# A change to a kernel

A Trainium2 kernel in raw Bass. Each change is traced through the code before it is run; then its result is given, and at the end why.

## The inputs

The reference program's inputs, by name, type and shape:

~~~text
x: float32 [8, 2048, 64]
adj: int32 [2048, 2048]
L0_gnn_W: float32 [64, 64]
L0_gnn_a: float32 [128, 2048]
L1_gnn_Wh: float32 [4, 64, 64]
L1_gnn_bh: float32 [4, 64]
L1_gnn_Wo: float32 [64, 256]
L1_gnn_bo: float32 [64]
L1_gnn_gamma: float32 [64]
L1_gnn_beta: float32 [64]
L2_gnn_weight: float32 [64, 64]
L2_gnn_a: float32 [128, 1]
L3_gnn_W: float32 [64, 64]
L3_gnn_a: float32 [128]
~~~

## The kernel

This version passes the check below. Parts that the changes do not touch are left out, as marked.

~~~python
import concourse.bass as bass
from concourse import mybir
from contextlib import ExitStack
F32 = mybir.dt.float32
F32R = mybir.dt.float32r
BF16 = mybir.dt.bfloat16
I32 = mybir.dt.int32
ALU = mybir.AluOpType
ACT = mybir.ActivationFunctionType
X_AXIS = mybir.AxisListType.X
B, N, D = 8, 2048, 64
P = 128
NB = N // P
H = 4
BANK = 512
NC = N // BANK
HALF = N // 2
MASKED = -1.0e30
EMPTY = -1.0e29
EPS = 1e-5
UNITS = 7
GAT2, ADD1, ADD2 = H, H + 1, H + 2
# ... lines 23 to 33 stand in the diff
        self.unit, self.t, self.hn, self.k = unit, t, hn, k
        self.gat = unit <= GAT2
        self.odd, self.pair, self.place = k % 2 == 1, k // 2, k % NB
class Segment:
    def __init__(self, order, carried, ahead, tasks):
        self.first = AHEAD if carried else 0
        self.rows, self.tasks = [], {}
        self.blocks = sum(2 for pair in order if pair)
        k = n_gat = n_add = act_tiles = dve_tiles = 0
        if ahead:
            order = order + pairs_of(GAT2, 2)[:AHEAD // 2]
        for pair in order:
# ... lines 46 to 48 left out
            unit, hn, first = pair
            for t in (first, first + 1):
                row = Row(unit, t, hn, k)
                row.slot = k % RING
                row.nth = n_gat if row.gat else n_add
                row.copier, row.count = [], []
                for q in range(NC):
                    by_dve = q >= 2 if row.gat else q >= 1
                    row.copier.append("dve" if by_dve else "act")
                    row.count.append(dve_tiles if by_dve else act_tiles)
                    dve_tiles, act_tiles = dve_tiles + by_dve, act_tiles + (not by_dve)
# ... lines 60 to 67 stand in the diff
        self.pairs = self.blocks // 2
        self.act_tiles = sum(r.copier.count("act") for r in own)
        self.dve_tiles = sum(r.copier.count("dve") for r in own)
# ... lines 71 to 77 stand in the diff
        return self.rows[step] if 0 <= step < len(self.rows) else None
# ... lines 79 to 95 stand in the diff
    return [(unit, hn, t) for t in range(0, NB, 2)]
def at(order, unit, t):
    rows = [(pair[0], pair[2] + r) if pair else None for pair in order for r in range(2 if pair else 1)]
# ... lines 99 to 106 stand in the diff
            tasks += [(first, "proj", u + 1, g), (first + 1, "low", u + 1, g), (first + 2, "hn", u + 1, g)]
    tasks += next_head(NB * (H - 1))
    end = NB * H
# ... lines 110 to 115 stand in the diff
        at_g = first + 7 + 4 * g
        tasks += [(at_g, "proj", 0, g), (at_g + 1, "low", 0, g), (at_g + 2, "hn", 0, g)]
    return tasks
def loop_order():
    heads = [pair for u, hn in ((0, 1), (1, 2), (2, 1), (3, 2)) for pair in pairs_of(u, hn)]
    first, second = pairs_of(ADD1, 0), pairs_of(ADD2, 0)
    turns_about = [pair for both in zip(first, heads[8:16]) for pair in both]
    return pairs_of(GAT2, 2) + heads[0:8] + turns_about + heads[16:24] + second[0:1] + heads[24:28] + second[1:2] \
        + heads[28:32] + second[2:8]
def main_loop():
    order = loop_order()
# ... lines 127 to 138 stand in the diff
            at_g = firsts[g]
            tasks += [(at_g, "proj", unit, g), (at_g + 1, "low", unit, g), (at_g + 2, "hn", unit, g)]
    tasks += next_head(80)
    last = at(order, H - 1, NB - 1)
    tasks += [(last + 1, "proj", GAT2, 0), (last + 2, "low", GAT2, 0), (last + 5, "hn", GAT2, 0)]
    tasks += [(last + 9, "proj", GAT2, 1), (last + 10, "low", GAT2, 1), (last + 11, "hn", GAT2, 1)]
    return Segment(order, True, True, tasks)
def epilogue():
    order = pairs_of(GAT2, 2) + [None] * END_GAP + pairs_of(ADD1, 0) + [None] * END_GAP + pairs_of(ADD2, 1)
    tasks = []
    a1, a2 = NB + END_GAP, 2 * (NB + END_GAP)
# ... lines 150 to 172 stand in the diff
    drain_link(dve)
    nc.vector.tensor_reduce(sums, x, axis=X_AXIS, op=ALU.add)
    drain_link(dve)
    nc.vector.scalar_tensor_tensor(out=x, in0=spread(sums, groups), scalar=-1.0 / D, in1=x,
                                   op0=ALU.mult, op1=ALU.add)
def variance(nc, dve, x, sq, var, var_ready):
    drain_link(dve)
    nc.vector.tensor_tensor(sq, x, x, ALU.mult)
# ... lines 181 to 183 left out
    nc.vector.tensor_scalar(var, var, 1.0 / D, EPS, ALU.mult, ALU.add).then_inc(var_ready, 1)
def spread(v, groups):
    return v.unsqueeze(2).to_broadcast([P, groups, D])
def gated_sum_layer(nc, x, xt, adj, w, at, x1, mask, ident, half_power, shut_by, out_sem):
    BD = B * D
# ... lines 189 to 191 left out
    ACCS = 5
    HALVES = 3
    KEPT = 5
    ctx = ExitStack()
    with ctx:
        def sb(name, shape, dt):
            return ctx.enter_context(nc.sbuf_tensor(name, shape, dt))
        def ps(name):
            return ctx.enter_context(nc.psum_tensor(name, [P, BANK], F32))
        def sem(name):
            return ctx.enter_context(nc.semaphore(name))
        with nc.sbuf_tensor("xtp", [P, PAIRS, N + 1], F32) as xtp:
# ... lines 204 to 210 left out
        hn = sb("hn", [P, NB, BD], F32)
# ... lines 212 to 217 left out
        xb = sb("xb0", [P, 2, BD], F32)
# ... lines 219 to 227 left out
        xt_in = [sem(f"xt_in{c}") for c in range(NC)]
# ... lines 229 to 256 left out
        xn = x.rearrange("b (k p) d -> p k b d", p=P)
# ... lines 258 to 261 left out
        def _(sp):
            def load_block(k):
                sp.dma_start(by_batch(xb[:, k % 2, :]), xn[:, k]).then_inc(blk_in[k % 2], 16)
# ... lines 265 to 268 left out
            for c in range(NC):
                for pair in range(PAIRS):
                    start, end = max(1, c * BANK), (c + 1) * BANK
                    sp.dma_start(xtp[:, pair, 1 + start:1 + end], xt[pair, :, start:end]).then_inc(xt_in[c], 16)
# ... lines 273 to 280 left out
            for n in range(NB + 2):
# ... lines 282 to 284 left out
                if n >= 2:
                    t = t1[:, (n - 2) % KEPT, :]
                    sp.wait_ge(x1_ready, n - 1)
                    sp.dma_start(x1n[:, n - 2, 0:B], by_batch(t)).then_inc(stored[(n - 2) % KEPT], 16)
                    sp.dma_start(x1n[:, n - 2, B], t[:, 0:D]).then_inc(stored[(n - 2) % KEPT], 16)
# ... lines 290 to 292 left out
        def _(pool):
# ... lines 294 to 298 left out
            nc.gpsimd.memset(ident[:], 0.0).then_inc(id_ready, 1)
# ... lines 300 to 303 left out
            for k in range(NB):
                pool.wait_ge(hn_copied, k + 1)
                drain_link(pool)
                nc.gpsimd.tensor_tensor(hsum[:], hsum[:], hn[:, k, :], ALU.add).then_inc(added, 1)
            def weigh_own(i):
# ... lines 309 to 311 left out
                a1 = ab[:, i % 2, 0:D].unsqueeze(1).to_broadcast([P, B, D])
# ... lines 313 to 317 left out
            def scale(i):
# ... lines 319 to 322 left out
                nc.gpsimd.tensor_tensor(by_batch(t1[:, i % KEPT, :]), by_batch(t1[:, i % KEPT, :]), spread(rstd, B),
                                        ALU.mult).then_inc(x1_ready, 1)
# ... lines 325 to 335 left out
        def _(pe):
            pe.wait_ge(w_in, 32)
            pe.wait_ge(id_ready, 5)
            def gather_first(j):
                pe.wait_ge(first_ready, j + 1)
                pe.wait_ge(parts_ready, j + 1)
                for i in range(JOUTER):
                    for part in range(2):
                        last = nc.tensor.matmul(acc[i][:], first[:, j % 2, i * P:(i + 1) * P],
                                                parts[:, part, j, :], start=(j == 0 and part == 0),
                                                stop=(j == NB - 1 and part == 1))
                    if j == NB - 1:
                        last.then_inc(acc_ready, 1)
                if j < NB - 1:
                    last.then_inc(first_used, 1)
            for k in range(NB):
# ... lines 352 to 355 left out
                for pair in range(PAIRS):
                    last = nc.tensor.matmul(ph[:, pair * P:(pair + 1) * P],
                                            xtp[:, pair, 1 + k * P:1 + (k + 1) * P], w2[:],
                                            start=True, stop=True)
                last.then_inc(h_ready, 1)
                if k >= 1:
                    pe.wait_ge(parts_ready, k)
                for pair in range(PAIRS):
                    last = nc.tensor.matmul(pshift[:, pair * P:(pair + 1) * P],
                                            xtp[:, pair, k * P:(k + 1) * P], w2[:],
                                            start=True, stop=True)
                last.then_inc(hs_ready, 1)
# ... lines 368 to 372 left out
            for i in range(JOUTER, NB):
# ... lines 374 to 376 left out
                for j in range(NB):
                    for part in range(2):
                        last = nc.tensor.matmul(acc[i % ACCS][:], column[:, i % 2, j, :],
                                                parts[:, part, j, :], start=(j == 0 and part == 0),
                                                stop=(j == NB - 1 and part == 1))
                last.then_inc(acc_ready, 1)
        @block.scalar
        def _(act):
# ... lines 385 to 387 left out
            def widen_column(i):
                if i >= JOUTER + 2:
                    act.wait_ge(acc_ready, i - 1)
                nc.scalar.copy(column[:, i % 2], mask[:, :, i * P:(i + 1) * P]).then_inc(column_ready, 1)
# ... lines 392 to 394 left out
            for k in range(NB):
                act.wait_ge(h_ready, k + 1)
                nc.scalar.copy(hn[:, k, :], ph[:]).then_inc(hn_copied, 1)
                act.wait_ge(hs_ready, k + 1)
                nc.scalar.copy(parts[:, 0, k, :], pshift[:]).then_inc(high_ready, 1)
# ... lines 400 to 402 left out
                nc.scalar.copy(first[:, k % 2, :], mask[:, k, 0:BANK]).then_inc(first_ready, 1)
# ... lines 404 to 407 left out
            nc.scalar.copy(hsum[:], psum[:]).then_inc(sum_copied, 1)
# ... lines 409 to 418 left out
        def _(dve):
# ... lines 420 to 429 left out
            def gate(i):
                t = t1[:, i % KEPT, :]
                a2 = ab[:, i % 2, D:2 * D].unsqueeze(1).to_broadcast([P, B, D])
                dve.wait_ge(acc_ready, i + 1)
                dve.wait_ge(left_ready, i + 1)
                nc.vector.tensor_tensor(by_batch(t2[:]), by_batch(acc[i % ACCS][:]), a2, ALU.mult).then_inc(acc_read, 1)
# ... lines 436 to 447 left out
            def subtract_mean(i):
# ... lines 449 to 452 left out
                nc.vector.scalar_tensor_tensor(out=by_batch(t), in0=spread(sums[:], B), scalar=-1.0 / D, in1=by_batch(t),
                                               op0=ALU.mult, op1=ALU.add).then_inc(centered, 1)
            def take_variance(i):
# ... lines 456 to 461 left out
                nc.vector.tensor_scalar(var, var, 1.0 / D, EPS, ALU.mult, ALU.add).then_inc(var_ready, 1)
# ... lines 463 to 481 left out
def attention_layers(nc, x1, out, whd, bh, wod, bo, gamma, beta, w2, a2, w3, a3,
                     mask, ident, half_power, shut_by):
    ctx = ExitStack()
    with ctx:
        def sb(name, shape, dt):
            return ctx.enter_context(nc.sbuf_tensor(name, shape, dt))
        def sem(name):
            return ctx.enter_context(nc.semaphore(name))
        xin = sb("xin", [P, 2, CH, D], F32)
        xb = sb("xb", [P, NB, D], F32)
        xz = sb("xz", [P, N], F32)
        xt = xz[0:D, :]
# ... lines 494 to 496 left out
        zt = sb("zt", [P, H, NB // 2, P], F32)
        ha = [sb(f"ha{i}", [P, N], F32R) for i in range(2)]
        hb = [sb(f"hb{i}", [P, N], F32R) for i in range(2)]
        hn = [sb(f"hn{i}", [P, NB, D], F32) for i in range(3)]
        rows = sb("rows", [P, RING, N], F32)
        sr = sb("sr", [P, N], F32)
        pt = sb("pt", [P, NB, SLOTS, P], F32)
        ot = sb("ot", [P, P], F32)
        ob = sb("ob", [P, 2, D], F32)
# ... lines 506 to 514 left out
        hc = sb("hc", [P, BANK], F32)
        bhs = sb("bhs", [P, H], F32)
        bos = sb("bos", [P, D], F32)
        gam = sb("gam", [P, D], F32)
        bet = sb("bet", [P, D], F32)
        st = sb("st", [P, 3, NB], F32)
        ls = sb("ls", [P, 2, NB], F32)
        rt = sb("rt", [P, NB], F32)
# ... lines 523 to 531 stand in the diff
        xb_in = sem("xb_in")
        x_done = sem("x_done")
        x_out = sem("x_out")
        x_ready = sem("x_ready")
# ... lines 536 to 556 left out
        pt_act = sem("pt_act")
        pt_dve = sem("pt_dve")
        pv_ready = sem("pv_ready")
        ot_ready = sem("ot_ready")
        back_ready = sem("back_ready")
        back_copied = sem("back_copied")
# ... lines 563 to 576 left out
        def _(sp):
# ... lines 578 to 590 left out
            ):
                sp.dma_start(tile, src).then_inc(const_in, 16)
# ... lines 593 to 596 left out
            def wait(count):
                sp.wait_ge(count.sem, count.n)
# ... lines 599 to 606 left out
            def load_chunk(src, c):
                read_c.n += 1
                wait(read_c)
                sp.dma_start(xin[:, c % 2], src[:, c * CH:(c + 1) * CH, :]).then_inc(xin_in[c % 2], 16)
            def follow(segment, src):
                for _, name, unit, g in segment.sequence():
                    if name == "low":
                        mirror_halves(unit, g)
                    elif name == "xn" and g < 2 and src is not None:
                        load_chunk(src, g + 2)
            src = x1[0].rearrange("(k p) d -> p k d", p=P)
            for c in range(2):
                sp.dma_start(xin[:, c], src[:, c * CH:(c + 1) * CH, :]).then_inc(xin_in[c], 16)
            sp.dma_start(xb[:], src).then_inc(xb_in, 16)
            for c in range(2, NC):
                load_chunk(src, c)
            for g in range(2):
                mirror_halves(0, g)
            src = x1[1].rearrange("(k p) d -> p k d", p=P)
            for c in range(2):
                load_chunk(src, c)
            follow(PROLOGUE, src)
            for b in range(B - 1):
# ... lines 630 to 636 stand in the diff
                    done_c.n += 1
                    wait(done_c)
                    sp.dma_start(dst[:, blocks, :], xb[:, blocks, :]).then_inc(x_out, 16)
                sent_c.n += 16 * NC
# ... lines 641 to 643 left out
            dst = out[B - 1].rearrange("(k p) d -> p k d", p=P)
            for c in range(NC):
                blocks = slice(c * CH, (c + 1) * CH)
                sp.wait_ge(x_done, (B - 1) * NC + c + 1)
                sp.dma_start(dst[:, blocks, :], xb[:, blocks, :]).then_inc(x_out, 16)
            sp.wait_ge(x_out, B * 16 * NC)
            for c in range(2):
                sp.wait_ge(xin_in[c], 16 * (2 * B + 2))
            sp.wait_ge(halves_in, 128 * ((H + 1) * B + 1))
        @block.gpsimd
        def _(pool):
# ... lines 655 to 658 left out
            sr_c = Count(sr_ready)
            tr_c = Count(tr_ready)
            mr_c = Count(mr_ready)
            def wait(count, n=None):
                pool.wait_ge(count.sem, count.n if n is None else n)
            def run_task(name, unit, c):
                blocks = slice(c * CH, (c + 1) * CH)
                yc, xbc, rstd = y[:, blocks, :], xb[:, blocks, :], st[:, 2, blocks]
                if name in ("lb", "ld", "rb"):
                    norms.n += 1
                    wait(norms)
                    nc.gpsimd.tensor_tensor(rstd, st[:, 1, blocks], half_power[:, 0:CH], ALU.pow)
                    drain_link(pool)
                if name == "lb":
                    nc.gpsimd.tensor_tensor(yc, yc, spread(rstd, CH), ALU.mult)
                    drain_link(pool)
                    nc.gpsimd.tensor_tensor(yc, yc, each(gam), ALU.mult)
                    drain_link(pool)
                    nc.gpsimd.tensor_tensor(yc, yc, each(bet), ALU.add)
                    if c == 0:
                        xb_c.n += 16
                        wait(xb_c)
                    drain_link(pool)
                    nc.gpsimd.tensor_tensor(xbc, xbc, yc, ALU.add).then_inc(mid_ready, 1)
                elif name in ("ld", "rb"):
                    nc.gpsimd.tensor_tensor(xbc, xbc, spread(rstd, CH), ALU.mult)\
                      .then_inc(x_done if unit == ADD2 else x_ready, 1)
                elif name == "r":
                    sr_c.n += 1
            def each(v):
                return v[:].unsqueeze(1).to_broadcast([P, CH, D])
            def mask_row(row):
                if row.t == 0:
                    wait(sr_c)
# ... lines 693 to 696 left out
                wait(tr_c, tr_c.n + NC * (row.slot_user + 1))
                masked = nc.gpsimd.tensor_tensor(rows[:, row.slot, :], sr[:], mask[:, row.t, :], ALU.add)
                if row.unit == ADD2:
                    drain_link(pool)
                    own = rows[:, row.slot, row.t * P:(row.t + 1) * P]
                    masked = nc.gpsimd.tensor_tensor(own, own, shut[:], ALU.add)
                masked.then_inc(mr_ready, 1)
            def finish(row):
                p, unit = row.pair, row.unit
# ... lines 706 to 712 stand in the diff
                dst = y[:, row.t - 1:row.t + 1, :]
                scales = rc[:, row.place - 1:row.place + 1].unsqueeze(2).to_broadcast([P, 2, D])
                drain_link(pool)
                wait(rc_c, rc_c.n + p + 1)
                if not row.gat:
                    nc.gpsimd.tensor_tensor(dst, ob[:], scales, ALU.mult).then_inc(out_done, 1)
                    return
                nc.gpsimd.tensor_tensor(dst, ob[:], scales, ALU.mult)
# ... lines 721 to 740 left out
        def _(pe):
            xin_c = [Count(xin_in[c]) for c in range(2)]
            xr_c = Count(x_ready)
            xn_c = Count(xn_ready)
            xt_c = Count(xt_ready)
            hc_c = Count(hc_ready)
            halves_c = Count(halves_in)
            hn_c = Count(hn_ready)
            lr_c = Count(lr_ready)
            sr_c = Count(sr_ready)
            read_c = Count(scores_read)
            exp_c = Count(exp_ready)
            copied = {"act": Count(pt_act), "dve": Count(pt_dve)}
            back_c = Count(back_copied)
# ... lines 755 to 792 stand in the diff
                    heads = H if unit == GAT2 else 1
                    for q in range(CH):
                        own = slice(q * P, (q + 1) * P)
                        for u in range(heads):
                            for side in range(2):
                                part = slice(side * D, (side + 1) * D)
                                if unit == GAT2:
                                    weights, moving = wo[part, u, :], zt[part, u, CH * c + q, :]
                                else:
                                    first = (2 * c + side) * BANK + q * P
                                    weights, moving = wh[:, unit, :], xt[:, first:first + P]
# ... lines 804 to 837 stand in the diff
                    wait(halves_c)
                for half in range(2):
                    if row.k:
                        wait(read_c, read_c.n + 2 * (row.k - 1) + half + 1)
                    for c in range(half * NC // 2, (half + 1) * NC // 2):
                        cols = slice(c * BANK, (c + 1) * BANK)
                        moving = ha[i][:, cols]
                        nc.tensor.matmul(pss[:, cols], ha[i][:, rows_t], moving, start=True, stop=False)
# ... lines 846 to 860 stand in the diff
                    turned = rcw[:]
# ... lines 862 to 870 stand in the diff
                    wait_copy(row, q)
                if half == 0 and (row.pair or ot_c.n):
                    wait(ot_c, ot_c.n + row.pair)
                for r in range(half * NB // 2, (half + 1) * NB // 2):
                    for side in range(2):
                        last = nc.tensor.matmul(
                            po[side * D:(side + 1) * D, 0:P], hn[row.hn][:, r, :], pt[:, r, first + side, :],
                            start=(r == 0), stop=(r == NB - 1))
# ... lines 879 to 886 stand in the diff
                        dot_products(row)
                    for task in segment.tasks.get(s, ()):
                        run_task(*task)
                    if row and row.t == 0:
                        wait(hn_c)
                    if turned:
                        wait(exp_c, exp_c.n + turned.k + 1)
# ... lines 894 to 916 left out
        def _(act):
            xn_c = Count(xn_psum)
            xt_c = Count(xt_psum)
            proj_c = Count(proj_psum)
            hc_c = Count(hc_ready)
            low_c = Count(low_ready)
            hn_c = Count(hn_psum)
            right_c = Count(right_psum)
            sr_c = Count(sr_ready)
# ... lines 926 to 928 left out
            pv_c = Count(pv_ready)
            back_c = Count(back_ready)
            out_c = Count(out_done)
            def wait(count, n=None):
                act.wait_ge(count.sem, count.n if n is None else n)
# ... lines 934 to 942 stand in the diff
                elif name == "xt":
                    next_of(xt_c)
                    nc.scalar.copy(xc, px[0:D, :]).then_inc(xt_ready, 1)
                elif name == "proj":
                    i = PROJ[unit]
                    if low_c.n:
                        wait(low_c)
                    low_c.n += 1
                    next_of(proj_c)
                    nc.scalar.copy(hc[:], px[:]).then_inc(hc_ready, 1)
                    next_of(hc_c)
                    nc.scalar.copy(own_columns(ha[i], slice(0, D), unit, c, 0), by_block(hc[0:D, :]))
                    nc.scalar.copy(own_columns(hb[i], slice(D, P), unit, c, 1), by_block(hc[D:P, :]))\
                      .then_inc(high_ready, 1)
                elif name == "hn":
                    next_of(hn_c)
                    both = hn[hn_of(unit)][:, 2 * CH * c:2 * CH * (c + 1), :]
                    both = both.rearrange("p (k s) d -> p k s d" if unit == GAT2 else "p (s k) d -> p k s d", s=2)
                    nc.scalar.copy(both,
                                   px[:].rearrange("p (k s d) -> p k s d", s=2, d=D)).then_inc(hn_ready, 1)
                elif name == "h":
                    next_of(hn_c)
                    lr_c.n += 1
                    pair = px[:, 0:CH * (D + 2)].rearrange("p (k d) -> p k d", d=D + 2)
                    nc.scalar.mul(ls[:, unit - ADD1, blocks].unsqueeze(2), pair[:, :, D:D + 1], 1.0 - SLOPES[unit])
                    nc.scalar.copy(rt[:, blocks].unsqueeze(2), pair[:, :, D + 1:D + 2]).then_inc(lr_ready, 1)
                    nc.scalar.copy(hn[hn_of(unit)][:, blocks, :], pair[:, :, 0:D]).then_inc(hn_ready, 1)
                elif name == "r":
# ... lines 971 to 979 stand in the diff
                if row.pair >= 2 or pv_c.n:
# ... lines 981 to 999 stand in the diff
                if row.t == 0 and half == 0:
                    wait(lr_c)
                    wait(sr_c)
                wait(read_c, read_c.n + 2 * (row.k - 1) + half + 1)
                nc.scalar.activation(pss[:, cols], sr[:, cols], ACT.Relu, scale=(1.0 - slope) / slope,
# ... lines 1005 to 1012 stand in the diff
                    for task in segment.tasks.get(s, ()):
                        run_task(*task)
                    copy_tile(turned, 0)
                    copy_tile(turned, 1)
# ... lines 1017 to 1039 left out
        def _(dve):
# ... lines 1041 to 1043 left out
            lift_c = Count(lift_ready)
            mr_c = Count(mr_ready)
            tr_c = Count(tr_ready)
            pv_c = Count(pv_ready)
            out_c = Count(out_done)
# ... lines 1049 to 1054 stand in the diff
                count.n += 1
                wait(count)
            def run_task(name, unit, c):
                cols = slice(c * BANK, (c + 1) * BANK)
                blocks = slice(c * CH, (c + 1) * CH)
                yc, xbc, sq = y[:, blocks, :], xb[:, blocks, :], tmp[:]
                sums, var = (st[:, n, blocks] for n in range(2))
                if name == "low":
                    i = PROJ[unit]
                    next_of(high_c)
                    for side, half, high, low in ((0, slice(0, D), ha[i], hb[i]), (1, slice(D, P), hb[i], ha[i])):
                        last = nc.vector.tensor_tensor(
                            own_columns(low, half, unit, c, side), by_block(hc[half, :]),
                            own_columns(high, half, unit, c, side).bitcast(F32), ALU.subtract)
                    last.then_inc(low_ready, 1)
                elif name == "la":
                    wait(out_c, out_c.n + where[0].row_of(GAT2, CH * (c + 1) - 1).pair + 1)
                    drain_link(dve)
                    nc.vector.scalar_tensor_tensor(out=yc, in0=yc, scalar=0.2, in1=yc, op0=ALU.mult,
                                                   op1=ALU.max)
                    center(nc, dve, yc, sums, CH)
                elif name == "lb":
                    variance(nc, dve, yc, sq, var, var_ready)
                elif name == "lc":
                    next_of(mid_c)
                    center(nc, dve, xbc, sums, CH)
                elif name in ("ld", "rb"):
                    variance(nc, dve, xbc, sq, var, var_ready)
                elif name == "ra":
                    wait(out_c, out_c.n + where[0].row_of(unit, CH * (c + 1) - 1).pair + 1)
                    drain_link(dve)
                    nc.vector.tensor_tensor(xbc, xbc, yc, ALU.add)
                    center(nc, dve, xbc, sums, CH)
            def masked_scores(row, half):
                cols = slice(half * HALF, (half + 1) * HALF)
                scores = rows[:, row.slot, cols]
                if half == 0:
                    if not row.gat:
                        wait(mr_c, mr_c.n + row.nth + 1)
                    elif row.slot_user >= 0 or tr_c.n:
                        wait(tr_c, tr_c.n + NC * (row.slot_user + 1))
                else:
                    drain_link(dve)
                count = scores_c if row.gat else lift_c
                wait(count, count.n + 2 * row.nth + half + 1)
                nc.vector.tensor_tensor_reduce(
                    out=scores, in0=pss[:, cols], in1=mask[:, row.t, cols] if row.gat else scores,
                    scale=-1.0, scalar=(-2 * MASKED if half == 0 else nm[:, row.place, 0:1]),
                    op0=ALU.add, op1=ALU.min, accum_out=nm[:, row.place, half:half + 1]).then_inc(scores_read, 1)
            def copy_tile(row, q):
                if not row or row.copier[q] != "dve":
                    return
                if row.pair >= 2 or pv_c.n:
# ... lines 1108 to 1114 stand in the diff
                nc.vector.scalar_tensor_tensor(out=part, in0=part, scalar=0.2, in1=part, op0=ALU.mult,
                                               op1=ALU.max).then_inc(z_ready, 1)
            def invert_sums(row):
                pair = slice(row.place - 1, row.place + 1)
                wait(exp_c, exp_c.n + row.k + 1)
                if row.unit >= H:
                    nc.vector.reciprocal(rc[:, pair], rs[:, pair]).then_inc(rc_ready, 1)
                    return
                if row.pair or back_c.n:
                    wait(back_c, back_c.n + row.pair)
                nc.vector.reciprocal(rcw[:].rearrange("p (r n) -> p r n", r=2),
# ... lines 1126 to 1140 stand in the diff
                        run_task(*task)
                    copy_tile(turned, 2)
                    copy_tile(turned, 3)
                    if segment.odd(s - 4):
                        invert_sums(segment.odd(s - 4))
                tr_c.n += NC * segment.blocks
                pv_c.n += segment.pairs
# ... lines 1148 to 1155 left out
            for k in range(2):
                for side in range(2):
# ... lines 1158 to 1161 left out
                    last = nc.vector.tensor_reduce(wl[D:P, k, D + side:D + side + 1], wa, axis=X_AXIS, op=ALU.add)
            last.then_inc(slopes_set, 1)
            run_segments(run_segment)
def build(nc, x, xt, adj, w0, a0, whd, bh, wod, bo, gamma, beta, w2, a2, w3, a3, out):
    x1 = nc.dram_tensor("x1", [B + 1, N, D], F32).ap()
    with ExitStack() as ctx:
        mask = ctx.enter_context(nc.sbuf_tensor("mask", [P, NB, N], BF16))
        shut_by = ctx.enter_context(nc.sbuf_tensor("shut_by", [P, NB], F32))
        ident = ctx.enter_context(nc.sbuf_tensor("ident", [P, P], F32))
# ... lines 1171 to 1208 left out
~~~

## The check

Each version is built for the chip and then run in the instruction-level simulator with its race detector on. The run must end, and the outputs must be finite and agree with the reference within bounds. A version can fail by a data race, a semaphore race, a deadlock, NaN or inf, wrong values, a read of memory that it has not written, or a refusal by the build. The simulator fills memory that was never written with NaN and refuses most reads of bytes that still belong to an earlier tile.

## Change 1, to the kernel above

~~~diff
--- before.py
+++ after.py
@@ -23,11 +23,13 @@
 SLOPES = {ADD1: 0.01, ADD2: 0.2}
 CH = NB // NC
 AHEAD = 8
-TAIL = 8
+TAIL = 9
 GAP = 8
-END_GAP = 9
+END_GAP = 10
 SLOTS = 4
 RING = 4
+BANKS = 3
+SIDE = ("xn", "xt", "proj", "hn", "h", "r")
 PROJ = {GAT2: 0, 0: 1, 1: 0, 2: 1, 3: 0}
 class Row:
     def __init__(self, unit, t, hn, k):
@@ -60,8 +62,8 @@
                 self.rows.append(row)
                 n_gat, n_add, k = n_gat + row.gat, n_add + (not row.gat), k + 1
         blocks = [r for r in self.rows if r]
-        for before, row in zip([None] + blocks, blocks):
-            row.slot_user, row.before = row.k - RING, before
+        for row in blocks:
+            row.slot_user = row.k - RING
         own = [r for r in blocks if r.k < self.blocks]
         self.gats = sum(r.gat for r in own)
         self.adds = len(own) - self.gats
@@ -71,7 +73,27 @@
         self.steps = range(self.first, len(self.rows) + (0 if ahead else TAIL))
         for step, name, unit, c in tasks:
             self.tasks.setdefault(step, []).append((name, unit, c))
-        assert all(k == "before" or int(k) in self.steps for k in self.tasks), self.tasks.keys()
+        assert all(int(k) in self.steps for k in self.tasks), self.tasks.keys()
+        self.bank = {}
+    def uses(self):
+        for s in self.steps:
+            row, turned = self.row(s), self.row(s - 2)
+            yield None, (1900 if row and row.gat else 0), 0
+            for key in self.side_uses(s):
+                yield key, 600, 1300
+            for q in (0, 1):
+                if turned:
+                    yield ("turn", turned.k, q), 440, 900
+            yield None, 1950 * bool(self.odd(s - 3) or self.odd(s - 4)), 0
+            if self.back(s):
+                yield ("back", self.back(s).pair), 150, 2600
+            for key in self.side_uses(s + 0.5):
+                yield key, 600, 2600
+            for q in (2, 3):
+                if turned:
+                    yield ("turn", turned.k, q), 440, 1100
+    def side_uses(self, key):
+        return [task for task in self.tasks.get(key, []) if task[0] in SIDE]
     def tasks_at(self, step):
         return self.tasks.get(step, []) + self.tasks.get(step + 0.5, [])
     def row(self, step):
@@ -79,17 +101,14 @@
     def odd(self, step):
         row = self.row(step)
         return row if row and row.odd else None
-    def behind_head(self, row):
-        earlier = [r for r in self.rows if r and r.k == row.k - 2]
-        return earlier[0].unit < H if earlier else False
     def back(self, step):
-        return self.odd(step - 5)
+        return self.odd(step - 6)
     def finished(self, step):
-        return self.odd(step - 6)
+        return self.odd(step - 7)
     def row_of(self, unit, t):
         return [r for r in self.rows if r and r.unit == unit and r.t == t and r.k < self.blocks][0]
     def sequence(self):
-        return [(s, *task) for s in sorted(k for k in self.tasks if k != "before") for task in self.tasks[s]]
+        return [(s, *task) for s in sorted(self.tasks) for task in self.tasks[s]]
     def tally(self, *names):
         return sum(name in names for tasks in self.tasks.values() for name, _, _ in tasks)
 def pairs_of(unit, hn):
@@ -99,8 +118,7 @@
     return rows.index((unit, t))
 def prologue():
     order = [pair for u, hn in ((0, 1), (1, 2), (2, 1), (3, 2)) for pair in pairs_of(u, hn)] + [None] * GAP
-    tasks = [("before", "xn", 0, c) for c in range(NC)]
-    tasks += [("before", name, 0, g) for g in range(2) for name in ("proj", "low", "hn")]
+    tasks = []
     for u in range(H - 1):
         for g in range(2):
             first = NB * u + 5 + 4 * g
@@ -110,6 +128,9 @@
     tasks += [(end, "proj", GAT2, 0), (end + 1, "low", GAT2, 0), (end + 4, "hn", GAT2, 0)]
     tasks += [(end + GAP - 1, name, GAT2, 1) for name in ("proj", "low", "hn")]
     return Segment(order, False, True, tasks)
+def start():
+    tasks = [(0, "xn", 0, c) for c in range(NC)]
+    return Segment([], False, False, tasks + [(0, name, 0, g) for g in range(2) for name in ("proj", "low", "hn")])
 def next_head(first):
     tasks = [(first + (2, 3, 4, 5.5)[c], "xn", 0, c) for c in range(NC)]
     for g in range(2):
@@ -127,12 +148,12 @@
     tasks = []
     for c in range(NC):
         n = CH * c
-        tasks += [(10 + n, "la", GAT2, c), (11 + n, "lb", GAT2, c), (13 + n, "lc", GAT2, c), (14 + n, "ld", GAT2, c)]
-        tasks += [(15.5 + n, "xt", ADD1, c), (16 + n, "h", ADD1, c), (17 + n, "r", ADD1, c)]
+        tasks += [(11 + n, "la", GAT2, c), (12 + n, "lb", GAT2, c), (14 + n, "lc", GAT2, c), (15 + n, "ld", GAT2, c)]
+        tasks += [(16.5 + n, "xt", ADD1, c), (17 + n, "h", ADD1, c), (18 + n, "r", ADD1, c)]
         for unit in (ADD1, ADD2):
             end = at(order, unit, n + CH - 1)
-            tasks += [(end + 7, "ra", unit, c), (end + 8, "rb", unit, c)]
-        xt = (65.5, 67.5, 69.5, 71.5)[c]
+            tasks += [(end + 8, "ra", unit, c), (min(end + 9, len(order) + AHEAD - 1), "rb", unit, c)]
+        xt = (65.5, 68.5, 70.5, 72.5)[c]
         tasks += [(xt, "xt", ADD2, c), (xt + 0.5, "h", ADD2, c), (xt + 1.5, "r", ADD2, c)]
     for unit, firsts in ((1, (21, 27)), (2, (46, 54)), (3, (74, 77))):
         for g in range(2):
@@ -150,23 +171,36 @@
     for c in range(NC):
         n = CH * c
         names = ("la", "lb", "lc", "ld", "xt", "h", "r")
-        times = (10, 11, 12, 13, 14, 14.5, 15) if c < NC - 1 else (10, 10, 11, 11, 12, 12, 12)
+        times = (11, 12, 13, 14, 15, 15.5, 16) if c < NC - 1 else (11, 11, 12, 12, 13, 13, 13)
         tasks += [(n + time, name, ADD1 if name in ("xt", "h", "r") else GAT2, c) for name, time in zip(names, times)]
-        rb, xt, h = (11, 12, 12.5) if c < NC - 1 else (10, 11, 11)
-        tasks += [(a1 + n + 10, "ra", ADD1, c), (a1 + n + rb, "rb", ADD1, c)]
+        rb, xt, h = (12, 13, 13.5) if c < NC - 1 else (11, 12, 12)
+        tasks += [(a1 + n + 11, "ra", ADD1, c), (a1 + n + rb, "rb", ADD1, c)]
         tasks += [(a1 + n + xt, "xt", ADD2, c), (a1 + n + h, "h", ADD2, c)]
-        tasks += [(a1 + (17, 18, 21, 24)[c], "r", ADD2, c)]
-        tasks += [(a2 + n + 10, "ra", ADD2, c), (a2 + n + 10, "rb", ADD2, c)]
+        tasks += [(a1 + (17, 18, 22, 25)[c], "r", ADD2, c)]
+        tasks += [(a2 + n + 11, "ra", ADD2, c), (a2 + n + 11, "rb", ADD2, c)]
     return Segment(order, True, False, tasks)
-PROLOGUE, LOOP, EPILOGUE = prologue(), main_loop(), epilogue()
+def place_in_banks(segments):
+    now, free = 0, [0] * BANKS
+    for segment in segments:
+        for key, taken, held in segment.uses():
+            if key is None:
+                now += taken
+                continue
+            bank = free.index(min(free))
+            now = max(now, free[bank]) + taken
+            free[bank] = now + held
+            assert key not in segment.bank
+            segment.bank[key] = bank
+START, PROLOGUE, EPILOGUE = start(), prologue(), epilogue()
+TURNS = [main_loop() for _ in range(B - 1)]
+RUNS = [START, PROLOGUE] + TURNS + [EPILOGUE]
+place_in_banks(RUNS)
 class Count:
     def __init__(self, sem):
         self.sem, self.n = sem, 0
 def run_segments(run):
-    run(PROLOGUE)
-    for _ in range(B - 1):
-        run(LOOP)
-    run(EPILOGUE)
+    for segment in RUNS:
+        run(segment)
 def drain_link(eng):
     eng.drain()
 def center(nc, dve, x, sums, groups):
@@ -523,9 +557,8 @@
         av = y[D:P, 0:4, :]
         wa = y[D:P, 4:5, :]
         pss = ctx.enter_context(nc.psum_tensor("pss", [P, N], F32))
-        tp = [ctx.enter_context(nc.psum_tensor(f"tp{i}", [P, BANK], F32)) for i in range(2)]
+        ring = [ctx.enter_context(nc.psum_tensor(f"ring{i}", [P, BANK], F32)) for i in range(BANKS)]
         po = ctx.enter_context(nc.psum_tensor("po", [P, BANK], F32))
-        px = ctx.enter_context(nc.psum_tensor("px", [P, BANK], F32))
         const_in = sem("const_in")
         slopes_set = sem("slopes_set")
         xin_in = [sem(f"xin_in{c}") for c in range(2)]
@@ -630,7 +663,7 @@
                 src = x1[b + 2].rearrange("(k p) d -> p k d", p=P)
                 for c in range(2):
                     load_chunk(src, c)
-                follow(LOOP, src)
+                follow(TURNS[b], src)
                 dst = out[b].rearrange("(k p) d -> p k d", p=P)
                 for c in range(NC):
                     blocks = slice(c * CH, (c + 1) * CH)
@@ -706,7 +739,7 @@
                 wait(copied_c, copied_c.n + p + 1)
                 if unit < H:
                     dst = zt[:, unit, row.t // 2, :]
-                    nc.gpsimd.tensor_tensor(dst, ot[:], ob[:].rearrange("p r n -> p (r n)"), ALU.mult)
+                    nc.gpsimd.tensor_tensor(dst, dst, ob[:].rearrange("p r n -> p (r n)"), ALU.mult)
                     drain_link(pool)
                     nc.gpsimd.tensor_scalar(dst, dst, bhs[:, unit:unit + 1], None, ALU.add).then_inc(out_done, 1)
                     return
@@ -755,38 +788,42 @@
             ot_c = Count(ot_ready)
             z_c = Count(z_ready)
             rc_c = Count(rc_ready)
-            px_copied = [None]
+            freed, where, used = [None] * BANKS, [None], [None]
             def wait(count, n=None):
                 pe.wait_ge(count.sem, count.n if n is None else n)
             def wait_copy(row, q):
                 count = copied[row.copier[q]]
                 wait(count, count.n + row.count[q] + 1)
-            def px_free():
-                if px_copied[0] is not None:
-                    wait(px_copied[0])
-            def px_used(count):
+            def take(*key):
+                used[0] = where[0].bank[key]
+                if freed[used[0]]:
+                    pe.wait_ge(*freed[used[0]])
+                return ring[used[0]]
+            def give(count, n):
+                freed[used[0]] = count.sem, n
+            def handed(count):
                 count.n += 1
-                px_copied[0] = count
+                give(count, count.n)
             def run_task(name, unit, c):
                 cols = slice(c * BANK, (c + 1) * BANK)
                 if name == "xn":
-                    px_free()
+                    px = take(name, unit, c)
                     xin_c[c % 2].n += 16
                     wait(xin_c[c % 2])
                     for q in range(CH):
                         last = nc.tensor.transpose(px[0:D, q * P:(q + 1) * P], xin[:, c % 2, q, :], ident[:])
                     last.then_inc(xn_psum, 1)
-                    px_used(xn_c)
+                    handed(xn_c)
                 elif name == "xt":
-                    px_free()
+                    px = take(name, unit, c)
                     xr_c.n += 1
                     wait(xr_c)
                     for q in range(CH):
                         last = nc.tensor.transpose(px[0:D, q * P:(q + 1) * P], xb[:, c * CH + q, :], ident[:])
                     last.then_inc(xt_psum, 1)
-                    px_used(xt_c)
+                    handed(xt_c)
                 elif name == "proj":
-                    px_free()
+                    px = take(name, unit, c)
                     if unit == GAT2:
                         z_c.n += 2 if c else (H - 1) * NC + 2
                     wait(z_c if unit == GAT2 else xn_c)
@@ -804,34 +841,34 @@
                                 last = nc.tensor.matmul(px[part, own], weights, moving,
                                                         start=(u == 0), stop=(u == heads - 1))
                     last.then_inc(proj_psum, 1)
-                    px_used(hc_c)
+                    handed(hc_c)
                     halves_c.n += 64
                 elif name == "hn":
-                    px_free()
+                    px = take(name, unit, c)
                     wait(hc_c)
                     for q in range(CH):
                         block = slice(q * P, (q + 1) * P)
                         last = nc.tensor.transpose(px[:, block], hc[:, block], ident[:])
                     last.then_inc(hn_psum, 1)
-                    px_used(hn_c)
+                    handed(hn_c)
                 elif name == "h":
-                    px_free()
+                    px = take(name, unit, c)
                     wait(xt_c)
                     for q in range(CH):
                         last = nc.tensor.matmul(px[:, q * (D + 2):(q + 1) * (D + 2)], xc[:, q * P:(q + 1) * P],
                                                 wl[D:P, unit - ADD1, :], start=True, stop=True)
                     last.then_inc(hn_psum, 1)
                     lr_c.n += 1
-                    px_used(hn_c)
+                    handed(hn_c)
                 elif name == "r":
-                    px_free()
+                    px = take(name, unit, c)
                     wait(lr_c)
                     for q in range(CH):
                         k = c * CH + q
                         last = nc.tensor.transpose(px[:, q * P:(q + 1) * P],
                                                    rt[:, k:k + 1].to_broadcast([P, P]), ident[:])
                     last.then_inc(right_psum, 1)
-                    px_used(sr_c)
+                    handed(sr_c)
             def dot_products(row):
                 i, rows_t = PROJ[row.unit], slice(row.t * P, (row.t + 1) * P)
                 if row.t == 0:
@@ -846,15 +883,14 @@
                         last = nc.tensor.matmul(pss[:, cols], hb[i][:, rows_t], moving, start=False, stop=True)
                     last.then_inc(scores_ready, 1)
             def turn(row, q):
-                if q >= 2:
-                    wait_copy(row, q - 2)
-                elif row.before:
-                    wait_copy(row.before, q + 2)
+                tile = take("turn", row.k, q)
                 for r in range(CH):
                     jb = CH * q + r
-                    last = nc.tensor.transpose(tp[q % 2][:, r * P:(r + 1) * P],
+                    last = nc.tensor.transpose(tile[:, r * P:(r + 1) * P],
                                                rows[:, row.slot, jb * P:(jb + 1) * P], ident[:])
                 last.then_inc(tr_ready, 1)
+                count = copied[row.copier[q]]
+                give(count, count.n + row.count[q] + 1)
             def turn_back(row):
                 if row.unit < H:
                     wait(rc_c, rc_c.n + row.pair + 1)
@@ -862,9 +898,9 @@
                 else:
                     wait(ot_c, ot_c.n + row.pair + 1)
                     turned = ot[:]
-                px_free()
-                nc.tensor.transpose(px[:, 0:P], turned, ident[:]).then_inc(back_ready, 1)
-                px_used(back_c)
+                tile = take("back", row.pair)
+                nc.tensor.transpose(tile[:, 0:P], turned, ident[:]).then_inc(back_ready, 1)
+                handed(back_c)
             def sum_values(row, half):
                 first = (row.k - 1) % SLOTS
                 for q in (2 * half, 2 * half + 1):
@@ -879,8 +915,7 @@
                 if half == 1:
                     last.then_inc(pv_ready, 1)
             def run_segment(segment):
-                for task in segment.tasks.get("before", ()):
-                    run_task(*task)
+                where[0] = segment
                 for s in segment.steps:
                     row, turned = segment.row(s), segment.row(s - 2)
                     if row and row.gat:
@@ -934,9 +969,13 @@
             def next_of(count):
                 count.n += 1
                 wait(count)
+            where = [None]
+            def tile_of(*key):
+                return ring[where[0].bank[key]]
             def run_task(name, unit, c):
                 cols = slice(c * BANK, (c + 1) * BANK)
                 blocks = slice(c * CH, (c + 1) * CH)
+                px = tile_of(name, unit, c) if name in SIDE else None
                 if name == "xn":
                     next_of(xn_c)
                     nc.scalar.copy(xt[:, cols], px[0:D, :]).then_inc(xn_ready, 1)
@@ -971,9 +1010,9 @@
                     next_of(right_c)
                     sr_c.n += 1
                     nc.scalar.mul(sr[:, cols], px[:], SLOPES[unit]).then_inc(sr_ready, 1)
-            where = [None]
             def hn_of(unit):
-                return [r.hn for r in where[0].rows if r and r.unit == unit][0]
+                rows_of = where[0].rows if where[0].blocks else PROLOGUE.rows
+                return [r.hn for r in rows_of if r and r.unit == unit][0]
             def copy_tile(row, q):
                 if not row or row.copier[q] != "act":
                     return
@@ -981,19 +1020,21 @@
                     wait(pv_c, pv_c.n + row.pair - 1)
                 wait(tr_c, tr_c.n + NC * row.k + q + 1)
                 nc.scalar.copy(pt[:, CH * q:CH * (q + 1), row.k % SLOTS, :],
-                               tp[q % 2][:].rearrange("p (j n) -> p j n", n=P)).then_inc(pt_act, 1)
+                               tile_of("turn", row.k, q)[:].rearrange("p (j n) -> p j n", n=P)).then_inc(pt_act, 1)
             def take_sums(row):
+                wait(pv_c, pv_c.n + row.pair + 1)
+                if row.unit < H:
+                    nc.scalar.copy(zt[:, row.unit, row.t // 2, :], po[:, 0:P]).then_inc(ot_ready, 1)
+                    return
                 if row.pair or back_c.n:
-                    used = out_c if where[0].behind_head(row) else back_c
-                    wait(used, used.n + row.pair)
-                wait(pv_c, pv_c.n + row.pair + 1)
+                    wait(back_c, back_c.n + row.pair)
                 nc.scalar.copy(ot[:], po[:, 0:P]).then_inc(ot_ready, 1)
             def take_back(row):
                 if row.pair or out_c.n:
                     wait(out_c, out_c.n + row.pair)
                 wait(back_c, back_c.n + row.pair + 1)
                 nc.scalar.copy(ob[:].rearrange("p r n -> p (r n)"),
-                               px[:, 0:P]).then_inc(back_copied, 1)
+                               tile_of("back", row.pair)[:, 0:P]).then_inc(back_copied, 1)
             def lift_row(row, half):
                 slope = SLOPES[row.unit]
                 cols = slice(half * HALF, (half + 1) * HALF)
@@ -1005,8 +1046,6 @@
                                      bias=ls[:, row.unit - ADD1, row.t:row.t + 1]).then_inc(lift_ready, 1)
             def run_segment(segment):
                 where[0] = segment
-                for task in segment.tasks.get("before", ()):
-                    run_task(*task)
                 for s in segment.steps:
                     row, turned, following = segment.row(s), segment.row(s - 2), segment.row(s + 1)
                     additive = following if following and not following.gat else None
@@ -1049,6 +1088,8 @@
             exp_c = Count(exp_ready)
             back_c = Count(back_ready)
             where = [None]
+            def tile_of(*key):
+                return ring[where[0].bank[key]]
             def wait(count, n=None):
                 dve.wait_ge(count.sem, count.n if n is None else n)
             def next_of(count):
@@ -1108,7 +1149,7 @@
                     wait(pv_c, pv_c.n + row.pair - 1)
                 wait(tr_c, tr_c.n + NC * row.k + q + 1)
                 nc.vector.tensor_copy(pt[:, CH * q:CH * (q + 1), row.k % SLOTS, :],
-                                      tp[q % 2][:].rearrange("p (j n) -> p j n", n=P)).then_inc(pt_dve, 1)
+                                      tile_of("turn", row.k, q)[:].rearrange("p (j n) -> p j n", n=P)).then_inc(pt_dve, 1)
             def bend_block(row):
                 part = zt[:, row.unit, (row.t + 1 - CH) // 2:(row.t + 1) // 2, :]
                 wait(out_c, out_c.n + row.pair + 1)
@@ -1126,15 +1167,13 @@
                                      rs[:, pair].unsqueeze(2).to_broadcast([P, 2, D])).then_inc(rc_ready, 1)
             def run_segment(segment):
                 where[0] = segment
-                for task in segment.tasks.get("before", ()):
-                    run_task(*task)
                 for s in segment.steps:
                     row, turned = segment.row(s), segment.row(s - 2)
                     if row:
                         masked_scores(row, 0)
                         masked_scores(row, 1)
                     copy_tile(turned, 1)
-                    finished = segment.row(s - 7)
+                    finished = segment.row(s - 8)
                     if finished and finished.unit < H and finished.t % CH == CH - 1:
                         bend_block(finished)
                     for task in segment.tasks_at(s):
~~~

### Trace

1. Hunks, in order:
- Constants: `TAIL` 9, `END_GAP` 10, `BANKS` 3, and `SIDE`.
- `Segment`: `row.before` and the "before" tasks go; `uses()` and `self.bank` arrive.
- `back` moves to `step - 6` and `finished` to `step - 7`; `behind_head` goes.
- `prologue` gives its early tasks to `start()`.
- `main_loop` shifts its task times by one or so and caps `rb`.
- `epilogue` shifts its times.
- `place_in_banks` and `RUNS` replace the fixed run list.
- PSUM: `tp` x2 and `px` become `ring` x3.
- SP follows `TURNS[b]`.
- Pool multiplies `dst` (`zt`) by `ob`, no longer `ot`.
- PE: `take`/`give`/`handed` replace `px_free` and the `tp` waits.
- ACT: `take_sums` writes `zt` for heads; tiles come from `tile_of`.
- DVE: tiles come from `tile_of`; `bend_block` moves to `s - 8`.

2. PSUM space. `pss` is [P, 2048] F32, four banks; `ring` takes three and `po` one: eight. Before it was 4 + 2 + 1 + 1, also eight. The Trainium skill's PSUM page gives 8 banks of 2 KiB per partition, so this fits exactly.

3. Can a ring bank be rewritten before its reader is done? `take` runs `pe.wait_ge(*freed[used[0]])`. `give` stores the copier's semaphore and value, for a turn `count.n + row.count[q] + 1`. `handed` stores a tuple at once, so later growth of the Count does not alter the recorded value. The bank index comes from one table for writer and reader. `freed` is kept in PE's real order, so an imprecise time model in `uses()` costs only time. Closed by `freed[used[0]] = count.sem, n`.

4. Does `zt` now lose a guard? ACT writes `zt[:, unit, t // 2]` in `take_sums`. The earlier reader is PE's GAT2 `proj`, and ACT's own `proj` task runs `next_of(proj_c)` for both groups before the next batch's heads. Pool's in-place work ends in `out_done`, `bend_block` waits on it and ends in `z_ready`, and PE waits `z_c` before that `proj`. The reuse is ordered by that chain. Pool's read waits `copied_c` for pair p, whose copy is on ACT; the ACT lines that place `take_sums` before `take_back` are left out. For additive rows `ot` waits `back_c` up to `row.pair`, covering the previous reader.

5. Does the later `back` stall `invert_sums`? For a head's pair ending at row k (`unit < H`), `invert_sums` runs at DVE step k + 4 and waits for the previous pair's back, which PE issues at (k - 2) + 6 = k + 4. DVE reaches it after `copy_tile(turned, 3)`, and by the `uses()` order PE's back precedes turns 2 and 3. That back needs `rc` from step k + 2. No cycle appears. `la` at 4c + 11 waits for row 4c + 3, finished at 4c + 10: it closes too.

6. `START`: rows are empty, so its steps are 0 to 8; tasks sit at 0, and the assertion holds. `hn_of` uses `PROLOGUE.rows` when `blocks` is 0. SP still calls `mirror_halves(0, g)` itself and follows only from `PROLOGUE`. Closed.

7. The cap in `main_loop`: `(min(end + 9, len(order) + AHEAD - 1), "rb", unit, c)`. In what unit is `len(order)`? `pairs_of` returns `range(0, NB, 2)`, eight entries. `loop_order` has 8 GAT2, 32 head, 8 ADD1 and 8 ADD2 entries: 56 pairs. Steps count rows: `for t in (first, first + 1)` makes two per pair, so 112 plus 8 ahead, steps 8 to 119. The cap is 56 + 8 - 1 = 63, whereas the last step is 119.

8. Trips of that loop. ADD1 pair i is at pair index 16 + 2i, row 32 + 4i. Chunk ends are at rows 37, 45, 53, 61. `ra` falls at 45, 53, 61, 69; `rb` at 46, 54, 62 and min(70, 63) = 63. Thus chunk 3 has `rb` six steps before its `ra`. ADD2 pairs are at indices 40, 45, 50 to 55; chunk ends are 91, 103, 107, 111. `ra` falls at 99, 111, 115, 119, and every `rb` at min(100 or more, 63) = 63. All five are inside `self.steps`, so the assertion does not object.

9. Step 63 on DVE. Append order gives ADD2 c = 0, 1, 2, then ADD1 c = 3, then ADD2 c = 3. Each is `variance(nc, dve, xbc, sq, var, var_ready)`, which reads `xb` and writes `st[:, 1, blocks]`, with drains on DVE but no printed wait on Pool (three lines of `variance` are left out). Pool's `rb` waits `norms`, reads `st[:, 1, blocks]` in the pow, then writes `xbc` and increments `x_done` or `x_ready`.

10. Does anything order the two adjacent `rb` of chunk 3? After ADD1's `var_ready`, Pool reads `st[:, 1, 12:16]` and writes `xb[:, 12:16]`. DVE meanwhile starts ADD2's `variance` on the same chunk: it reads `xb[:, 12:16]` and rewrites `st[:, 1, 12:16]`. In the correct order, waits on `out_c` in `ra` and many steps lie between; here nothing printed does. Engines run in parallel and need a semaphore, as the Trainium skill's architecture page says. This is an unordered access pair in the first loop turn.

11. Further pairs. PE's `xt` for ADD2 at 65.5 waits for `x_ready`, already counted from ADD1's `rb`, while Pool's ADD2 multiply of `xb` at step 63 signals only `x_done`. SP's store of `xb` waits only on `x_done`, satisfied four times from step 63. SP reaches it after `follow`, whose last GAT2 "low" is at 99 + 10 = 109, while DVE's `ra` for ADD2 writes `xb` at 111, 115 and 119. That store reads `xb` beside those writes, and it would also send wrong values.

12. Could a hang come first? The `var_ready` counts stay paired, both engines taking the same task list, and `x_ready`/`x_done` are merely early. Waits are met too soon, never too late. Wrong values would also result, because normalisation precedes the sum, but outputs are compared only after the run. The forecast is a data race on `xb` and `st` at step 63 of the first loop turn, with the early output store as a second one.

Verdict before the run: it fails with a data race (chance of passing: 3 in 100).

### Result

The version failed with a data race.

~~~text
RaceCondition: Single-core race (core 0)
READ(xb) without proper synchronization with prior op WRITE(xb) which is Pool instruction #257, but this READ is only synchronized with Pool instructions through #255.
Prior Instruction I-2749 :  PL TensorTensor out=[dt.float32@xb_set+512:[[1024, 128], [1, 256]]] in=[dt.float32@xb_set+512:[[1024, 128], [1, 256]], dt.float32@st_set+40:[[48, 128], [1, 4], [0, 64]]] op=AluOpType.mult  update:S[x_ready]++1
Current Instruction I-65462 : DVE TensorTensor out=[dt.float32@tmp_set:[[256, 128], [1, 256]]] in=[dt.float32@xb_set+512:[[1024, 128], [1, 256]], dt.float32@xb_set+512:[[1024, 128], [1, 256]]] op=AluOpType.mult 
~~~

## Trying a fix

Steps 7 to 9 found this. `xb_set+512` and `st_set+40` are chunk 2: Pool's ADD1 `rb` from step 62, ending in `x_ready`, against DVE's ADD2 `variance` at step 63. The cap must count two rows per pair.

~~~diff
--- before.py
+++ after.py
@@ -153,5 +153,5 @@
         for unit in (ADD1, ADD2):
             end = at(order, unit, n + CH - 1)
-            tasks += [(end + 8, "ra", unit, c), (min(end + 9, len(order) + AHEAD - 1), "rb", unit, c)]
+            tasks += [(end + 8, "ra", unit, c), (min(end + 9, 2 * len(order) + AHEAD - 1), "rb", unit, c)]
         xt = (65.5, 68.5, 70.5, 72.5)[c]
         tasks += [(xt, "xt", ADD2, c), (xt + 0.5, "h", ADD2, c), (xt + 1.5, "r", ADD2, c)]
~~~

The cap becomes 112 + 8 - 1 = 119, the last step. Only the last ADD2 chunk, due at 120, meets it, and its `rb` is appended after its `ra` at 119. Every other `rb` follows its `ra` by one step, and the waits on `out_c` separate the units again. Semaphore totals do not change. The remaining risk is a deadlock or race in the new ring that the early failure hid, since some engine loops are left out. Chance of passing: 88 in 100.

The patched version passed the check.

The run confirms the bound: with `2 * len(order)` all `rb` tasks again follow their `ra`, and the simulator finds no further fault; the patched version was not run on a chip. The patch cures the fault, adds no wait and gives up nothing of the change. `epilogue` has no such cap, so no other printed place needs mending. No run tested the ring, `zt` or `START` hunks alone, so none of them is proven singly.

## Why change 1 failed

A bound on a schedule time must be in the unit of that time, and an `rb` task, which normalises `xb`, must stay behind the `ra` that centres it. The rule of order comes from the Trainium skill's architecture page: engines run in parallel and order only through semaphores. Before the change, `(end + 8, "rb", unit, c)` stood one step after `(end + 7, "ra", unit, c)`, whose `out_c` wait reaches past the earlier Pool write.

A chip would be harmed too, and normalising before the sum is wrong on any schedule; that is not run.

The trace in hindsight. Steps 7 to 9 decided it and hold. Step 10 picked chunk 3, but the report is about chunk 2, whose ADD2 `rb` comes earlier in step 63's own list. The mechanism is the same.

Step 11's two further pairs, the `xt` read and the early store, are not shown by the run, which stopped at its first report. The patched version has neither, since each ADD2 `rb` follows its `ra`. Step 4 leaned on left-out ACT lines, and step 12's pairing on Pool's left-out loop. The pass settles the doubts of steps 3 to 6 about ring banks, `zt`, `back` and `START` for the simulator only.

To carry over. When a change clamps a schedule time to the end of a segment, check that the bound is in the same unit as the time, here pairs against rows, and recompute every clamped task against the task it must follow.
